# Expert-FFN input path: split the normalised rows into fp16 high and low parts before a 16-bit PE transpose, with re-placed buffers, reordered ACT/DVE/PE steps and a new share-out of the weight pieces

A Trainium2 kernel in raw Bass, reviewed for correctness before it was run.

## The reference

~~~python
import numpy as np
import jax
import jax.numpy as jnp
def _softmax(x, axis=-1):
    return jax.nn.softmax(x, axis=axis)
def _gelu(x):
    return jax.nn.gelu(x, approximate=True)
def _silu(x):
    return jax.nn.silu(x)
def _sigmoid(x):
    return jax.nn.sigmoid(x)
def _layernorm(x, axis=-1, eps=1e-05):
    m = jnp.mean(x, axis=axis, keepdims=True)
    v = jnp.var(x, axis=axis, keepdims=True)
    return (x - m) / jnp.sqrt(v + eps)
def _scatter_add(tgt, idx, src, axis=0):
    return tgt.at[idx].add(src)
def _segment_sum(src, seg, n):
    return jax.ops.segment_sum(src, seg, n)
kernel_name = 'mk_xattn_ffn_d1_seqx_r4_246e97'
def setup_inputs(seed: int=0):
    np.random.seed(seed)
    _w = jnp.asarray
    def _rec_inputs():
        import jax
        import jax.numpy as jnp
        _rk = jax.random.key(seed)
        x = -0.0003929 + 0.9999 * jax.random.normal(jax.random.fold_in(_rk, 1), (2, 1024, 256), jnp.float32)
        _lenS = 1024 - jax.random.randint(jax.random.fold_in(_rk, 7), (2,), 0, max(1, 1024 // 4) + 1, jnp.int32)
        _lenS2 = 77 - jax.random.randint(jax.random.fold_in(_rk, 8), (2,), 0, max(1, 77 // 4) + 1, jnp.int32)
        _ctx_1024P = jax.random.normal(jax.random.fold_in(_rk, 11), (2, 16, 256), jnp.float32)
        _ctx_1024c = jax.random.dirichlet(jax.random.fold_in(_rk, 511), 0.3 * jnp.ones((16,), jnp.float32), (2, 77))
        _ctx_1024t = jnp.einsum('bsk,bkd->bsd', _ctx_1024c, _ctx_1024P)
        _ctx_1024t = _ctx_1024t * jax.lax.rsqrt(jnp.mean(jnp.square(_ctx_1024t)) + 1e-12) * 0.953939
        ctx_1024 = 2.81802e-05 + 1.00001 * (_ctx_1024t + 0.3 * jax.random.normal(jax.random.fold_in(_rk, 611), (2, 77, 256), jnp.float32))
        return (x, ctx_1024)
    x, ctx_1024 = _rec_inputs()
    def _L0_xattn_setup():
        import jax, jax.numpy as jnp
        import numpy as np
        B, LQ, LKV, D = (8, 512, 512, 256)
        key = jax.random.key(seed)
        k1, k2, k3, k4, k5, k6, k7 = jax.random.split(key, 7)
        s = 1.0 / np.sqrt(D)
        return {'query': jax.random.normal(k1, (B, LQ, D), jnp.float32), 'key': jax.random.normal(k2, (B, LKV, D), jnp.float32), 'value': jax.random.normal(k3, (B, LKV, D), jnp.float32), 'Wq': jax.random.uniform(k4, (D, D), jnp.float32, -s, s), 'bq': jax.random.uniform(k5, (D,), jnp.float32, -s, s), 'Wk': jax.random.uniform(k6, (D, D), jnp.float32, -s, s), 'bk': jax.random.uniform(k7, (D,), jnp.float32, -s, s), 'scale_factor': 32, 'dropout_p': 0}
    _L0_xattn_all = _L0_xattn_setup()
    _L0_xattn_in = {k: v for k, v in _L0_xattn_all.items() if k in ('Wq', 'bq', 'Wk', 'bk')}
    del _L0_xattn_all
    def _L0_ffn_setup():
        import jax, jax.numpy as jnp
        import numpy as np
        B, S, D, E, F = (2, 512, 256, 8, 1024)
        key = jax.random.key(seed)
        ks = jax.random.split(key, 4)
        return {'hidden_states': jax.random.normal(ks[0], (B, S, D), dtype=jnp.float32), 'Wr': jax.random.normal(ks[1], (D, E), dtype=jnp.float32) * (1.0 / np.sqrt(D)), 'W1': jax.random.normal(ks[2], (E, D, F), dtype=jnp.float32) * (1.0 / np.sqrt(D)), 'b1': jnp.zeros((E, F), dtype=jnp.float32), 'W2': jax.random.normal(ks[3], (E, F, D), dtype=jnp.float32) * (1.0 / np.sqrt(F)), 'b2': jnp.zeros((E, D), dtype=jnp.float32)}
    _L0_ffn_all = _L0_ffn_setup()
    _L0_ffn_in = {k: v for k, v in _L0_ffn_all.items() if k in ('Wr', 'W1', 'b1', 'W2', 'b2')}
    del _L0_ffn_all
    return {'x': x, 'ctx_1024': ctx_1024, 'L0_xattn_Wq': _L0_xattn_in['Wq'], 'L0_xattn_bq': _L0_xattn_in['bq'], 'L0_xattn_Wk': _L0_xattn_in['Wk'], 'L0_xattn_bk': _L0_xattn_in['bk'], 'L0_ffn_Wr': _L0_ffn_in['Wr'], 'L0_ffn_W1': _L0_ffn_in['W1'], 'L0_ffn_b1': _L0_ffn_in['b1'], 'L0_ffn_W2': _L0_ffn_in['W2'], 'L0_ffn_b2': _L0_ffn_in['b2']}
def reference(x, ctx_1024, L0_xattn_Wq, L0_xattn_bq, L0_xattn_Wk, L0_xattn_bk, L0_ffn_Wr, L0_ffn_W1, L0_ffn_b1, L0_ffn_W2, L0_ffn_b2):
    import jax
    import jax.numpy as jnp
    def _L0_xattn_ref(query, key, value, Wq, bq, Wk, bk, scale_factor, dropout_p):
        import jax, jax.numpy as jnp
        import numpy as np
        B, LQ, LKV, D = (8, 512, 512, 256)
        q = jnp.einsum('bld,ed->ble', query, Wq) + bq
        k = jnp.einsum('bld,ed->ble', key, Wk) + bk
        scores = jnp.einsum('bqd,bkd->bqk', q, k) / jnp.float32(scale_factor)
        attn = jax.nn.softmax(scores, axis=-1)
        return jnp.einsum('bqk,bkd->bqd', attn, value)
    def _L0_ffn_ref(hidden_states, Wr, W1, b1, W2, b2):
        import jax, jax.numpy as jnp
        import numpy as np
        B, S, D, E, F = (2, 512, 256, 8, 1024)
        b, s, d = hidden_states.shape
        e = Wr.shape[1]
        x = hidden_states.reshape(b * s, d)
        router_logits = x @ Wr
        router_probs = jax.nn.softmax(router_logits, axis=-1)
        expert_idx = jnp.argmax(router_probs, axis=-1)
        p_max = jnp.max(router_probs, axis=-1, keepdims=True)
        def expert_mlp(w1, bb1, w2, bb2):
            h = jax.nn.gelu(x @ w1 + bb1, approximate=False)
            return h @ w2 + bb2
        outs = jax.vmap(expert_mlp)(W1, b1, W2, b2)
        onehot = jax.nn.one_hot(expert_idx, e, dtype=x.dtype)
        next_states = jnp.einsum('te,etd->td', onehot, outs)
        out = p_max * next_states
        return out.reshape(b, s, d)
    x = x + _L0_xattn_ref(_layernorm(x, axis=-1), ctx_1024, ctx_1024, L0_xattn_Wq, L0_xattn_bq, L0_xattn_Wk, L0_xattn_bk, 32, 0)
    x = x + _L0_ffn_ref(_layernorm(x, axis=-1), L0_ffn_Wr, L0_ffn_W1, L0_ffn_b1, L0_ffn_W2, L0_ffn_b2)
    return x
_drawn_inputs = setup_inputs
def setup_inputs(seed=0):
    import zlib
    import numpy as np
    out = dict(_drawn_inputs(seed))
    spreads = {'L0_ffn_b1': (0.0, 0.352), 'L0_ffn_b2': (0.0, 0.1)}
    factors = {'L0_xattn_bq': 7.953, 'L0_xattn_bk': 8.0}
    for name, (base, spread) in spreads.items():
        noise = np.random.default_rng([zlib.crc32(name.encode()), seed]).standard_normal(out[name].shape)
        drawn = base * np.exp(spread * noise) if base else spread * noise
        out[name] = jnp.asarray(drawn.astype(out[name].dtype))
    for name, factor in factors.items():
        out[name] = (out[name] * factor).astype(out[name].dtype)
    return out
~~~

## The kernel before

This version passed the check below.

Parts that the change does not touch are left out, as marked.

~~~python
from contextlib import ExitStack
import concourse.bass as bass
from concourse import mybir
ALU = mybir.AluOpType
ACT = mybir.ActivationFunctionType
AXX = mybir.AxisListType.X
F32 = mybir.dt.float32
F16 = mybir.dt.float16
I32 = mybir.dt.int32
P = 128
D = 256
KD = D // P
B, S = 2, 1024
CTX = 77
E, F = 8, 1024
FC = F // P
TOKENS = B * S
TILES = TOKENS // P
TPB = S // P
GT = 4
GROUPS = TILES // GT
SLOTS = (TOKENS + E * (P - 1)) // P
MIN_SLOTS = TOKENS // P
IN_USE, IN_TIME = SLOTS, SLOTS + 1
ST = SLOTS + 2
ROW = D + 4
MEAN, RSTD, PMAX = D, D + 1, D + 2
EPS = 1e-5
ATT_SCALE = 1.0 / 32.0
XS = 64.0
WS = 64.0
HS = 16.0
WE = 2 * KD * F
PIECE = 1024
PIECES = E * 4
RING = 6
LATE_RING = 4
FAR = 8192.0
def build(nc, x, ctx, wq, bq, wk, bk, wr, w1, b1, w2, b2, out):
    assert SLOTS >= E and (TOKENS + 1) < FAR
    with ExitStack() as stack:
        def sb(name, shape, dt=F32):
            return stack.enter_context(nc.sbuf_tensor(name, shape, dt))
        def sem(name):
            return stack.enter_context(nc.semaphore(name))
        scratch = nc.dram_tensor("token_rows", [TOKENS + 1, ROW], F32, kind="Internal").ap()
        w1_pair = sb("w1_pair", [P, E * WE], F16)
        w2_pair = sb("w2_pair", [P, E * WE], F16)
        stage = sb("stage", [P, LATE_RING, PIECE])
        b2_rep = sb("b2_rep", [P, E * D])
        b1_T = sb("b1_T", [P, E * FC])
        gathered = sb("gathered", [P, SLOTS * ROW])
        xT = [gathered[:, g * 1024:(g + 1) * 1024].rearrange("p (k n) -> p k n", k=KD) for g in range(GROUPS)]
        probs = gathered[:, 4096:4096 + GT * 80].rearrange("p (j c) -> p j c", j=GT)
        wq_sb = gathered[:, 4416:4928].rearrange("p (k d) -> p k d", k=KD)
        wk_sb = gathered[:, 4928:5440].rearrange("p (k d) -> p k d", k=KD)
        row_onehot = gathered[:, 4416:5440].bitcast(F16).rearrange("p (t r) -> p t r", t=TILES)
        wkT = gathered[:, 5440:5952].rearrange("p (k d) -> p k d", k=KD)
        scaled = gathered[:, 5440:5440 + GT * CTX].rearrange("p (j c) -> p j c", j=GT)
        rows = sb("rows", [P, TILES, ROW])
        rows_flat = rows[:, :, :].rearrange("p t r -> p (t r)")
        h = rows_flat[:, 0:F]
        xs = [rows_flat[:, F + i * D:F + (i + 1) * D] for i in range(2)]
        x_hi = [rows_flat[:, F + 2 * D + i * P:F + 2 * D + (i + 1) * P].bitcast(F16) for i in range(2)]
        x_lo = [rows_flat[:, F + 3 * D + i * P:F + 3 * D + (i + 1) * P].bitcast(F16) for i in range(2)]
        h_hi = [rows_flat[:, 2048 + i * 512:2560 + i * 512].bitcast(F16) for i in range(2)]
        h_lo = [rows_flat[:, 3072 + i * 512:3584 + i * 512].bitcast(F16) for i in range(2)]
        ident = sb("ident", [P, P])
        before = sb("before", [P, P], F16)
        ones16 = sb("ones16", [P, P], F16)
        ones8 = sb("ones8", [P, E])
        iota_r = sb("iota_r", [P, P], F16)
        iota_s = sb("iota_s", [P, ST], I32)
        token1 = sb("token1", [P, TILES])
        rev = sb("rev", [P, E])
        steps128 = sb("steps128", [P, TILES - 1])
        not_first = sb("not_first", [P, E * TILES])
        neg_half = sb("neg_half", [P, GT])
        neg_mean = gathered[:, 3816:3944]
        zero_row = sb("zero_row", [1, ROW])
        ctx_sb = sb("ctx_sb", [CTX, B, D + E])
        ctxT = gathered[:, 3072:3380].rearrange("p (k c) -> p k c", k=KD)
        kT = gathered[:, 3380:3688].rearrange("p (k c) -> p k c", k=KD)
        qkT = sb("qkT", [P, KD, B, CTX + E])
        qbias = sb("qbias", [P, B * CTX])
        wq_stats = sb("wq_stats", [P, KD, 6])
        wq_mean = sb("wq_mean", [P, KD, 2])
        logit_x = sb("logit_x", [P, TILES, E])
        logits = sb("logits", [P, TILES, E])
        bq_sb = sb("bq_sb", [P, KD])
        bk_sb = sb("bk_sb", [P, KD])
        b1_sb = gathered[0:E * FC, 3688:3688 + P]
        wr_sb = sb("wr_sb", [P, KD, E])
        probsT = sb("probsT", [P, GT * P])
        stats = sb("stats", [P, GT, 6])
        smax = sb("smax", [P, GT])
        nbias = sb("nbias", [P, GT])
# ... lines 98 to 105 left out
        lsum = sb("lsum", [P, TPB])
        chosen = sb("chosen", [P, E, TILES], F16)
        upto = gathered[:, 4096:4224]
        place = gathered[:, 4224:4352]
        more = sb("more", [P, E, TILES - 1])
        extra = sb("extra", [P, E])
        last = sb("last", [P, E])
        base = sb("base", [P, E])
        pos = sb("pos", [P, TILES], I32)
        pos_row = sb("pos_row", [P, TILES], I32)
        pos_rowf = sb("pos_rowf", [P, TILES])
        pos_slot = sb("pos_slot", [P, TILES], I32)
        slot_eq = gathered[:, 0:TILES * ST // 2].bitcast(F16).rearrange("p (t s) -> p t s", t=TILES)
        done_e = sb("done_e", [1, ST, E])
        slot_ef = sb("slot_ef", [1, ST])
# ... lines 121 to 129 left out
        out_sb = [probsT[:, i * D:(i + 1) * D] for i in range(2)]
        y_sb = sb("y_sb", [P, D])
        psum = stack.enter_context(nc.psum_tensor("psum", [P, 8, 512], F32))
        bank = [psum[:, i, :] for i in range(8)]
        ps_xT = [bank[0], bank[1]]
        ps_pT = bank[2]
        ps_sc = bank[3].rearrange("p (j c) -> p j c", j=GT)
        ps_att = psum[:, 4:4 + GT, 0:D + E]
        ps_rank = bank[3][:, 128:256]
        ps_total = bank[3][:, 256:384]
        ps_inv = bank[3][:, 384:384 + ST]
        ps_h = [[bank[0], bank[1]], [bank[2], bank[3]]]
        ps_x = [bank[4][:, 0:D], bank[6][:, 0:D]]
        ps_y = [bank[5], bank[7]]
        ctx_in, wk_in, wq_in, small_in, b1_in, b2_in = (sem(n) for n in (
            "ctx_in", "wk_in", "wq_in", "small_in", "b1_in", "b2_in"))
        x_in = [sem(f"x_in{g}") for g in range(GROUPS)]
        piece_in = [sem(f"piece_in{r}") for r in range(RING)]
        rows_out = [sem(f"rows_out{b}") for b in range(B)]
        zero_out = sem("zero_out")
        filled, consts = sem("filled"), sem("consts")
        setup_T, setup_TC, setup_k, setup_kC, setup_q, setup_qC = (sem(n) for n in (
            "setup_T", "setup_TC", "setup_k", "setup_kC", "setup_q", "setup_qC"))
        wq_centred, wr_mean_ready, wr_centred, ctx_wr_ready, ctx_wr_copied = (sem(n) for n in (
            "wq_centred", "wr_mean_ready", "wr_centred", "ctx_wr_ready", "ctx_wr_copied"))
        piece_hi = sem("piece_hi")
        lo_by_dve, lo_by_pool, piece_scaled = sem("lo_by_dve"), sem("lo_by_pool"), sem("piece_scaled")
        var_ready, rstd_ready, xT_ready, xT_copied = (sem(n) for n in (
            "var_ready", "rstd_ready", "xT_ready", "xT_copied"))
        score_ready, nbias_ready, exp_ready, probs_ready, pT_ready, pT_copied, att_ready, x1_ready = (
            sem(n) for n in ("score_ready", "nbias_ready", "exp_ready", "probs_ready", "pT_ready", "pT_copied",
                             "att_ready", "x1_ready"))
        logits_ready = sem("logits_ready")
        ldiff_ready, lexp_ready, rows_ready, chosen_ready, rank_ready = (sem(n) for n in (
            "ldiff_ready", "lexp_ready", "rows_ready", "chosen_ready", "rank_ready"))
        slot_ready, onehot_ready, onehot_by_pool, inv_ready, index_ready, table_ready = (sem(n) for n in (
            "slot_ready", "onehot_ready", "onehot_by_pool", "inv_ready", "index_ready", "table_ready"))
        dve_step = sem("dve_step")
        got = [sem(f"got{i}") for i in range(AHEAD)]
        landed = sem("landed")
        stored = [sem(f"stored{i}") for i in range(2)]
        xs_ready, fT_ready, xhi_ready, xlo_ready, mm1_ready, gelu_ready = (sem(n) for n in (
            "xs_ready", "fT_ready", "xhi_ready", "xlo_ready", "mm1_ready", "gelu_ready"))
        hhi_ready, hlo_ready, mm2_ready, y_ready, out_ready = (sem(n) for n in (
            "hhi_ready", "hlo_ready", "mm2_ready", "y_ready", "out_ready"))
        y_half = sem("y_half")
        x_v = x.rearrange("b (p i j) d -> b i p j d", p=P, j=GT)
        rows_v = scratch[1:TOKENS + 1, :].rearrange("(b p j) r -> b p j r", b=B, p=P)
        out_rows = out.rearrange("b s d -> (b s) d")
        def place_of(i):
            if i >= EARLY_PIECES:
                return (i - EARLY_PIECES) % LATE_RING
            if i in POOL_PIECES:
                return LATE_RING + POOL_PIECES.index(i) % (RING - LATE_RING)
            return sum(n not in POOL_PIECES for n in range(i)) % LATE_RING
        def before_in_place(i):
            return max((n for n in range(i) if place_of(n) == place_of(i)), default=None)
        def piece_views(i):
            at = place_of(i)
# ... lines 189 to 197 left out
            at = e * WE + (kind - 2) * 2 * PIECE
            pair = w2_pair[:, at:at + 2 * PIECE].rearrange("p (c t d) -> p c t d", t=2, d=D)
            return src, place.rearrange("p (c d) -> p c d", d=D), pair[:, :, 0, :], pair[:, :, 1, :]
        def wait_split(engine, i):
            if i in POOL_PIECES:
                engine.wait_ge(lo_by_pool, POOL_PIECES.index(i) + 1)
            else:
                engine.wait_ge(lo_by_dve, sum(n not in POOL_PIECES for n in range(i + 1)))
        def wait_lo(engine, i):
            by_pool = sum(1 for n in range(i + 1) if n in POOL_PIECES)
            if by_pool:
                engine.wait_ge(lo_by_pool, by_pool)
            if i + 1 - by_pool:
                engine.wait_ge(lo_by_dve, i + 1 - by_pool)
        STATS = [("x", g) for g in range(GROUPS)] + [("x1", g) for g in range(GROUPS)]
        seq_of = {key: n for n, key in enumerate(STATS)}
        block = stack.enter_context(nc.Block())
        def slot_offsets(table, engine, width):
            _, values = nc.values_load_multi_w_load_instructions(
                table[0:1, 0:ST], engines=[engine], min_val=0, max_val=(E - 1) * width,
                skip_runtime_bounds_check_because="the table is clamped to the last expert where it is written")
            return values[:SLOTS], values[IN_USE], values[IN_TIME]
        def steps_in_use(engine, in_use, step, last_step):
            def from_step(s):
# ... lines 222 to 233 left out
        def _(sp):
# ... lines 235 to 275 left out
            with sp.If(in_time > len(LATE_FIRST) - 1):
                for s in range(AHEAD, SLOTS):
                    if s - AHEAD < len(more):
                        load_piece(more[s - AHEAD])
                    relay(s)
            with sp.Else():
                for i in more:
                    load_piece(i)
                for s in range(AHEAD, SLOTS):
                    relay(s)
        @block.gpsimd
        def _(pool):
            pool.memset(zero_row[:, :], 0.0)
            pool.memset(ident[:, :], 0.0)
            pool.memset(before[:, :], 1.0)
            pool.memset(not_first[:, :], 1.0)
            pool.memset(ones16[:, :], 1.0)
            pool.memset(neg_mean, -1.0 / D)
            pool.memset(ones8[:, :], 1.0)
            pool.memset(neg_half[:, :], -0.5).then_inc(filled, 1)
            pool.wait_ge(filled, 1)
            pool.affine_select(out=ident[:, :], in_=ident[:, :], pattern=[[-1, P]], compare_op=ALU.not_equal,
                               fill=1.0, base=0, channel_multiplier=1).then_inc(consts, 1)
            pool.affine_select(out=before[:, :], in_=before[:, :], pattern=[[1, P]], compare_op=ALU.is_gt,
                               fill=0.0, base=0, channel_multiplier=-1)
            nf = not_first[:, :].rearrange("p (e t) -> p e t", e=E)
            pool.affine_select(out=nf, in_=nf, pattern=[[0, E], [1, TILES]], compare_op=ALU.is_gt,
                               fill=0.0, base=0, channel_multiplier=0)
            pool.iota(iota_r[:, :], pattern=[[1, P]], base=0, channel_multiplier=0,
                      allow_small_or_imprecise_dtypes=True)
            pool.iota(iota_s[:, :], pattern=[[1, ST]], base=0, channel_multiplier=0)
            pool.iota(token1[:, :].rearrange("p (b j) -> p b j", b=B), pattern=[[S, B], [1, TPB]], base=1,
                      channel_multiplier=TPB, allow_small_or_imprecise_dtypes=True)
            pool.iota(late_first[:, :], pattern=[[4, len(LATE_FIRST)]], base=LATE_FIRST[0], channel_multiplier=0,
                      allow_small_or_imprecise_dtypes=True)
            pool.iota(rev[:, :], pattern=[[-1, E]], base=E, channel_multiplier=0,
                      allow_small_or_imprecise_dtypes=True)
            pool.iota(steps128[:, :], pattern=[[P, TILES - 1]], base=P, channel_multiplier=0,
                      allow_small_or_imprecise_dtypes=True).then_inc(consts, 1)
            pieces = list(POOL_PIECES)
            def split(n):
                for _ in range(min(n, len(pieces))):
                    i = pieces.pop(0)
                    _, st, hi, lo = piece_views(i)
                    pool.wait_ge(piece_hi, i + 1)
                    pool.tensor_tensor(lo, st, hi, ALU.subtract).then_inc(lo_by_pool, 1)
            for n, (_, g) in enumerate(STATS):
                pool.wait_ge(var_ready, n + 1)
                pool.tensor_tensor(rows[:, g * GT:(g + 1) * GT, RSTD], rows[:, g * GT:(g + 1) * GT, RSTD],
                                   neg_half[:, :], ALU.pow).then_inc(rstd_ready, 1)
                split(SPLIT_POOL[n])
            def gather(s):
                pool.indirect_dma_start(
# ... lines 329 to 332 left out
            for t in range(DVE_ONEHOTS, TILES):
                pool.tensor_scalar(row_onehot[:, t, :], iota_r[:, :], pos_rowf[:, t:t + 1], token1[:, t:t + 1],
                                   ALU.is_equal, ALU.mult).then_inc(onehot_by_pool, 1)
            pool.wait_ge(index_ready, 2)
            pool.wait_ge(zero_out, 16)
# ... lines 338 to 363 left out
        def _(act):
            def copy_xT(g):
                act.wait_ge(xT_ready, g + 1)
                for k in range(KD):
                    ins = nc.scalar.copy(xT[g][:, k, :], ps_xT[k][:, :])
                ins.then_inc(xT_copied, 1)
            def split_hi(i):
                _, st, hi, _ = piece_views(i)
                act.wait_ge(piece_in[place_of(i)], 16 * sum(place_of(n) == place_of(i) for n in range(i + 1)))
                if i in POOL_PIECES:
                    nc.scalar.activation(st, st, ACT.Copy, scale=WS).then_inc(piece_scaled, 1)
                    act.wait_ge(piece_scaled, POOL_PIECES.index(i) + 1)
                    nc.scalar.activation(hi, st, ACT.Copy).then_inc(piece_hi, 1)
                else:
                    nc.scalar.activation(hi, st, ACT.Copy, scale=WS).then_inc(piece_hi, 1)
            todo = list(range(EARLY_PIECES))
            def split(n):
                for _ in range(min(n, len(todo))):
                    split_hi(todo.pop(0))
            act.wait_ge(setup_T, 1)
            nc.scalar.copy(wkT[:, 0, :], bank[0][:, 0:D])
            nc.scalar.copy(wkT[:, 1, :], bank[1][:, 0:D])
            for b in range(B):
                nc.scalar.copy(ctxT[:, :, b * CTX:(b + 1) * CTX],
                               bank[2][:, b * 2 * CTX:(b + 1) * 2 * CTX].rearrange("p (k c) -> p k c", k=KD))
            act.wait_ge(setup_T, 2)
            nc.scalar.copy(b1_T[:, :], bank[3][:, 0:E * FC]).then_inc(setup_TC, 1)
            act.wait_ge(setup_k, 1)
            act.wait_ge(small_in, 48)
            for k in range(KD):
                ins = nc.scalar.activation(kT[:, k, :], bank[5][:, k * B * CTX:(k + 1) * B * CTX], ACT.Identity,
# ... lines 395 to 397 left out
            split(FIRST_ACT[0])
            act.wait_ge(setup_q, 1)
            for k in range(KD):
                nc.scalar.copy(qkT[:, k, :, 0:CTX], bank[7][:, k * B * CTX:(k + 1) * B * CTX]
                               .rearrange("p (b c) -> p b c", b=B))
            nc.scalar.copy(qbias[:, :], bank[6][:, 0:B * CTX]).then_inc(setup_qC, 1)
            act.wait_ge(ctx_wr_ready, 1)
            nc.scalar.copy(ctx_sb[:, :, D:D + E], bank[5][0:CTX, 0:B * E].rearrange("c (b e) -> c b e", e=E)
                           ).then_inc(ctx_wr_copied, 1)
            def exps(g):
                act.wait_ge(nbias_ready, g + 1)
                if g:
                    act.wait_ge(pT_ready, g)
                for j in range(GT):
                    ins = nc.scalar.activation(probs[:, j, 0:CTX], scaled[:, j, :], ACT.Exp,
                                               bias=nbias[:, j:j + 1], scale=ATT_SCALE,
                                               accum_out=ssum[:, g * GT + j:g * GT + j + 1])
                ins.then_inc(exp_ready, 1)
            def copy_pT(g):
                act.wait_ge(pT_ready, g + 1)
                if g:
                    act.wait_ge(att_ready, g)
                nc.scalar.copy(probsT[0:CTX, :], ps_pT[0:CTX, :]).then_inc(pT_copied, 1)
            def logit_exp(b):
                act.wait_ge(ldiff_ready, b + 1)
                nc.scalar.activation(lexp[:, :, :], lscaled[:, :, :], ACT.Exp).then_inc(lexp_ready, 1)
            split(FIRST_ACT[1])
            copy_xT(1)
            for g in range(GROUPS):
                exps(g)
                if g + 2 < GROUPS:
                    copy_xT(g + 2)
                if g == GROUPS - 1:
                    logit_exp(0)
                split(SPLIT_ACT[g][0])
                copy_pT(g)
                split(SPLIT_ACT[g][1])
            split(len(todo))
            logit_exp(1)
            def x_high(s):
                q = s % 2
                act.wait_ge(fT_ready, s + 1)
                if s >= 2:
                    act.wait_ge(mm1_ready, 2 * s - 2)
                nc.scalar.activation(x_hi[q], ps_x[q], ACT.Copy, scale=XS).then_inc(xhi_ready, 1)
            def gelus(s, half):
                q = s % 2
                act.wait_ge(mm1_ready, 2 * s + half + 1)
                if s >= 1:
                    act.wait_ge(hlo_ready, 2 * s - 1 + half)
                for c in range(half * 4, half * 4 + 4):
                    ins = nc.scalar.activation(h[:, c * P:(c + 1) * P], ps_h[q][half][:, (c % 4) * P:(c % 4 + 1) * P],
                                               ACT.Gelu, bias=b1_T[:, bass.ds(b1_at[s] + c, 1)],
                                               scale=1.0 / (XS * WS))
                ins.then_inc(gelu_ready, 1)
            act.wait_ge(chosen_ready, 2)
            nc.scalar.activation(nbias[:, 0:1], nbias[:, 1:2], ACT.Gelu)
            act.wait_ge(table_ready, 1)
            b1_at, in_use, in_time = slot_offsets(slot_b1, mybir.EngineType.Activation, FC)
            x_high(0)
            x_high(1)
            gelus(0, 0)
            def step(s):
                gelus(s, 1)
                if s + 2 < SLOTS:
                    x_high(s + 2)
                gelus(s + 1, 0)
            def step_and_split(s):
                step(s)
                if EARLY_PIECES + s < PIECES:
                    split_hi(EARLY_PIECES + s)
            with act.If(in_time > len(LATE_FIRST) - 1):
                steps_in_use(act, in_use, step_and_split, lambda s: gelus(s, 1))
            with act.Else():
                for i in range(EARLY_PIECES, PIECES):
                    split_hi(i)
                steps_in_use(act, in_use, step, lambda s: gelus(s, 1))
        @block.tensor
        def _(pe):
            def mm(o, lhsT, rhs, start, stop):
                return nc.tensor.matmul(o, lhsT, rhs, start=start, stop=stop)
            def transposes(g):
                pe.wait_ge(x_in[g], 16)
# ... lines 481 to 484 left out
                for k in range(KD):
                    for j in range(GT):
                        ins = nc.tensor.transpose(ps_xT[k][:, j * P:(j + 1) * P],
                                                  rows[:, g * GT + j, k * P:(k + 1) * P], ident[:, :])
                ins.then_inc(xT_ready, 1)
            pe.wait_ge(consts, 1)
            pe.wait_ge(wk_in, 16)
            for k in range(KD):
                for m in range(KD):
                    nc.tensor.transpose(bank[k][:, m * P:(m + 1) * P], wk_sb[:, m, k * P:(k + 1) * P], ident[:, :])
            pe.wait_ge(ctx_in, 16)
            for b in range(B):
                for k in range(KD):
                    at = (b * KD + k) * CTX
                    ins = nc.tensor.transpose(bank[2][:, at:at + CTX], ctx_sb[:, b, k * P:(k + 1) * P],
                                              ident[0:CTX, 0:CTX])
            ins.then_inc(setup_T, 1)
            pe.wait_ge(b1_in, 16)
            nc.tensor.transpose(bank[3][:, 0:E * FC], b1_sb, ident[0:E * FC, 0:E * FC]).then_inc(setup_T, 1)
            pe.wait_ge(small_in, 48)
            for k in range(KD):
# ... lines 506 to 540 left out
            def probs_T(g):
# ... lines 542 to 544 left out
                for j in range(GT):
                    ins = nc.tensor.transpose(ps_pT[0:CTX, j * P:(j + 1) * P], probs[:, j, 0:CTX], ident[:, :])
                ins.then_inc(pT_ready, 1)
            def attend(g):
# ... lines 549 to 569 left out
            chosen_all = chosen[:, :, :].rearrange("p e t -> p (e t)")
            mm(ps_rank, before[:, :], chosen_all, True, True)
            mm(ps_total, ones16[:, :], chosen_all, True, True).then_inc(rank_ready, 1)
            pe.wait_ge(slot_ready, 2)
            for t in range(TILES):
                if t < DVE_ONEHOTS:
                    pe.wait_ge(onehot_ready, t + 1)
                else:
                    pe.wait_ge(onehot_by_pool, t + 1 - DVE_ONEHOTS)
                ins = mm(ps_inv, row_onehot[:, t, :], slot_eq[:, t, :], t == 0, t == TILES - 1)
            ins.then_inc(inv_ready, 1)
            def slot_T(s):
                q = s % 2
                pe.wait_ge(xs_ready, s + 1)
                if s >= 2:
                    pe.wait_ge(xlo_ready, s - 1)
                for k in range(KD):
                    ins = nc.tensor.transpose(ps_x[q][:, k * P:(k + 1) * P], xs[q][:, k * P:(k + 1) * P], ident[:, :])
                ins.then_inc(fT_ready, 1)
            def w1_at(at, lo, k, c):
                return w1_pair[:, bass.ds(at + (lo * KD * F + k * F + c * P), P)]
            def w2_at(at, c, n):
                return w2_pair[:, bass.ds(at + c * 2 * D, n * D)]
            def addresses(after, this, c):
                if after is not None:
                    for k in range(KD):
                        for lo in range(2):
                            pe.lower_ap(w1_at(after, lo, k, c), for_matmul_weights=True)
                if this is not None:
                    pe.lower_ap(w2_at(this, c - 1, 2))
            def layer1(s, c):
                q = s % 2
                if c == 0:
                    pe.wait_ge(xlo_ready, s + 1)
                    if s == 0:
                        wait_lo(pe, EARLY_PIECES - 1)
                    if s in LATE_FIRST:
                        wait_split(pe, EARLY_PIECES + 4 * LATE_FIRST.index(s) + 3)
                if c % 4 == 0 and s >= 2:
                    pe.wait_ge(gelu_ready, 2 * s - 3 + c // 4)
                o = ps_h[q][c // 4][:, (c % 4) * P:(c % 4 + 1) * P]
                terms = [(lo, v, k) for k in range(KD) for lo, v in ((1, x_hi[q]), (0, x_lo[q]), (0, x_hi[q]))]
                for n, (lo, v, k) in enumerate(terms):
                    ins = mm(o, w1_at(w_at[s], lo, k, c), v[:, k * P:(k + 1) * P], n == 0, n == len(terms) - 1)
                if c % 4 == 3:
                    ins.then_inc(mm1_ready, 1)
# ... lines 616 to 634 left out
            def step(s):
                for c in range(FC + 1):
                    addresses(w_at[s + 1] if c < FC else None, w_at[s] if c else None, c)
                    if c < FC:
                        layer1(s + 1, c)
                    if c == 1 and s + 2 < SLOTS:
                        slot_T(s + 2)
                    if c:
# ... lines 643 to 649 left out
        def _(dve):
# ... lines 651 to 673 left out
            def scale_scores(g):
# ... lines 675 to 686 left out
                link(nc.vector.reduce_max(smax[:, :], scaled, AXX))
                nc.vector.tensor_scalar(nbias[:, :], smax[:, :], -ATT_SCALE, None, ALU.mult).then_inc(nbias_ready, 1)
            def normalise(g):
                dve.wait_ge(exp_ready, g + 1)
# ... lines 691 to 718 left out
            def scale_logits(b):
# ... lines 720 to 723 left out
                nc.vector.tensor_tensor(lscaled[:, :, :], ldiff[:, :, :],
                                        rows[:, tiles, RSTD:RSTD + 1].to_broadcast([P, TPB, E]),
                                        ALU.mult).then_inc(ldiff_ready, 1)
            def largest_prob(b):
                tiles = slice(b * TPB, (b + 1) * TPB)
# ... lines 729 to 785 left out
            scale_logits(1)
            link(nc.vector.scalar_tensor_tensor(base[:, :], last[:, :], -1.0, extra[:, :], ALU.add, ALU.subtract))
            place3 = place[:, :].rearrange("p (e t) -> p e t", e=E)
            link(nc.vector.scalar_tensor_tensor(place3, base[:, :].unsqueeze(2).to_broadcast([P, E, TILES]), float(P),
                                                place3, ALU.mult, ALU.add))
            link(nc.vector.tensor_tensor(place3, place3, chosen[:, :, :], ALU.mult))
            with nc.allow_low_precision(reason="a sum of integers below 2^24, one of them not zero"):
                link(nc.vector.reduce_sum(pos[:, :], place3.rearrange("p e t -> p t e"), AXX))
# ... lines 794 to 800 left out
            for t in range(DVE_ONEHOTS):
                nc.vector.tensor_scalar(row_onehot[:, t, :], iota_r[:, :], pos_rowf[:, t:t + 1], token1[:, t:t + 1],
                                        ALU.is_equal, ALU.mult).then_inc(onehot_ready, 1)
            link(nc.vector.tensor_tensor(done_e[:, :, :], last[0:1, :].unsqueeze(1).to_broadcast([1, ST, E]),
                                         iota_s[0:1, :].unsqueeze(2).to_broadcast([1, ST, E]), ALU.is_le))
# ... lines 806 to 809 left out
            for table, width in ((slot_w, WE), (slot_b1, FC), (slot_b2, D)):
                nc.vector.tensor_scalar(table[:, 0:SLOTS], slot_ef[:, 0:SLOTS], float(E - 1), float(width),
                                        ALU.min, ALU.mult)
                nc.vector.tensor_copy(table[:, IN_USE:IN_USE + 1], last[0:1, E - 1:E])
                ins = nc.vector.tensor_copy(table[:, IN_TIME:ST], in_time_f[:, :])
            ins.then_inc(table_ready, 1)
            dve.wait_ge(inv_ready, 1)
            nc.vector.tensor_copy(from_row[:, :], ps_inv).then_inc(index_ready, 1)
            link(nc.vector.tensor_scalar(empty[:, :], ps_inv, 0.0, FAR, ALU.is_equal, ALU.mult))
            nc.vector.scalar_tensor_tensor(to_row[:, :], ps_inv, -1.0, empty[:, :], ALU.add, ALU.add
                                           ).then_inc(index_ready, 1)
            def col(s, c, n=1):
                return gathered[:, s * ROW + c:s * ROW + c + n]
            def slot_norm(s):
                dve.wait_ge(landed, s + 1)
                if s >= 2:
                    dve.wait_ge(fT_ready, s - 1)
                nc.vector.tensor_scalar(xs[s % 2], col(s, 0, D), col(s, MEAN), col(s, RSTD),
                                        ALU.subtract, ALU.mult).then_inc(xs_ready, 1)
            def x_low(s):
                dve.wait_ge(xhi_ready, s + 1)
                nc.vector.scalar_tensor_tensor(x_lo[s % 2], ps_x[s % 2], XS, x_hi[s % 2], ALU.mult, ALU.subtract
                                               ).then_inc(xlo_ready, 1)
            def h_split(s, half):
                q, part = s % 2, slice(half * F // 2, (half + 1) * F // 2)
                dve.wait_ge(gelu_ready, 2 * s + half + 1)
                if s >= 2:
                    dve.wait_ge(mm2_ready, s - 1)
                nc.vector.tensor_scalar(h_hi[q][:, part], h[:, part], HS, None, ALU.mult).then_inc(hhi_ready, 1)
                dve.wait_ge(hhi_ready, 2 * s + half + 1)
                nc.vector.scalar_tensor_tensor(h_lo[q][:, part], h[:, part], HS, h_hi[q][:, part],
                                               ALU.mult, ALU.subtract).then_inc(hlo_ready, 1)
            def finish(s):
                q = s % 2
                if s >= 1:
                    dve.wait_ge(out_ready, s)
                dve.wait_ge(mm2_ready, s + 1)
                nc.vector.scalar_tensor_tensor(y_sb[:, :], ps_y[q][:, 0:D], 1.0 / (HS * WS),
                                               b2_rep[:, bass.ds(b2_at[s], D)], ALU.mult, ALU.add).then_inc(y_half, 1)
                dve.wait_ge(y_half, s + 1)
                nc.vector.scalar_tensor_tensor(y_sb[:, :], ps_y[q][:, D:2 * D], 1.0 / (HS * WS), y_sb[:, :],
                                               ALU.mult, ALU.add).then_inc(y_ready, 1)
                dve.wait_ge(y_ready, s + 1)
                if s >= 2:
                    dve.wait_ge(stored[q], 16 * (s // 2))
                nc.vector.scalar_tensor_tensor(out_sb[q], y_sb[:, :], col(s, PMAX), col(s, 0, D),
                                               ALU.mult, ALU.add).then_inc(out_ready, 1)
            dve.wait_ge(b2_in, 16)
            dve.wait_ge(table_ready, 1)
            b2_at, in_use, in_time = slot_offsets(slot_b2, mybir.EngineType.DVE, D)
            slot_norm(0)
            slot_norm(1)
            x_low(0)
            x_low(1)
            slot_norm(2)
            h_split(0, 0)
            def step(s, late=False):
                h_split(s, 1)
                if s + 2 < SLOTS:
                    x_low(s + 2)
                if s >= 1:
                    finish(s - 1)
                h_split(s + 1, 0)
                if s + 3 < SLOTS:
                    slot_norm(s + 3)
                if late and EARLY_PIECES + s < PIECES:
                    split_lo(EARLY_PIECES + s)
            def last_step(s):
                h_split(s, 1)
                finish(s - 1)
                finish(s)
            with dve.If(in_time > len(LATE_FIRST) - 1):
                steps_in_use(dve, in_use, lambda s: step(s, late=True), last_step)
            with dve.Else():
                for i in range(EARLY_PIECES, PIECES):
                    split_lo(i)
                steps_in_use(dve, in_use, step, last_step)
POOL_PIECES = (3, 8, 13, 18)
SPLIT_POOL = (0, 0, 1, 1, 1, 1, 0, 0)
LATE_FIRST = (5, 9, 13)
LATE_PIECES = 4 * len(LATE_FIRST)
EARLY_PIECES = PIECES - LATE_PIECES
FIRST_ACT = (1, 5)
FIRST_DVE = (1, 1)
SPLIT_ACT = ((2, 2), (2, 2), (2, 2), (0, 2))
SPLIT_DVE = ((2, 2), (2, 2), (2, 2), (0, 2))
LOAD_X_AFTER = (1, 2, 3)
DVE_ONEHOTS = 12
AHEAD = 4
_INS = ["x", "ctx_1024", "L0_xattn_Wq", "L0_xattn_bq", "L0_xattn_Wk", "L0_xattn_bk", "L0_ffn_Wr", "L0_ffn_W1",
        "L0_ffn_b1", "L0_ffn_W2", "L0_ffn_b2"]
def kernel(**inputs):
    import numpy as _np
    import concourse.bacc as _bacc
    from concourse import mybir as _mybir
    from concourse.bass_utils import run_bass_kernel_spmd as _run
    nc = _bacc.Bacc("TRN2", target_bir_lowering=False, num_devices=1)
    arrays, args = {}, []
    for name in _INS:
        a = _np.ascontiguousarray(inputs[name])
        arrays[f"in_{name}_dram"] = a
        args.append(nc.dram_tensor(f"in_{name}_dram", a.shape, _mybir.dt.from_np(a.dtype), kind="ExternalInput").ap())
    args.append(nc.dram_tensor("out_0_dram", (B, S, D), F32, kind="ExternalOutput").ap())
# ... lines 913 to 916 left out
~~~

## The change

Each slot's normalised rows are scaled and split into fp16 high and low halves while tokens are still on partitions. PE then does four fp16 transposes in place of two fp32 ones, and ACT moves the transposed pair from PSUM to SBUF in a single copy. `xs` becomes a single buffer, the second row pair reuses `qkT`, and a new semaphore `xT_pair_copied` hands the pair to layer 1. The Pool engine takes five early weight pieces instead of four, which relieves the Vector engine.

~~~diff
--- before.py
+++ after.py
@@ -59,14 +59,16 @@
         scaled = gathered[:, 5440:5440 + GT * CTX].rearrange("p (j c) -> p j c", j=GT)
         rows = sb("rows", [P, TILES, ROW])
         rows_flat = rows[:, :, :].rearrange("p t r -> p (t r)")
         h = rows_flat[:, 0:F]
-        xs = [rows_flat[:, F + i * D:F + (i + 1) * D] for i in range(2)]
-        x_hi = [rows_flat[:, F + 2 * D + i * P:F + 2 * D + (i + 1) * P].bitcast(F16) for i in range(2)]
-        x_lo = [rows_flat[:, F + 3 * D + i * P:F + 3 * D + (i + 1) * P].bitcast(F16) for i in range(2)]
+        xs = rows_flat[:, F:F + D]
+        x_pair = [rows_flat[:, F + (2 + i) * D:F + (3 + i) * D].bitcast(F16) for i in range(2)]
+        x_hi = [pair[:, 0:D] for pair in x_pair]
+        x_lo = [pair[:, D:2 * D] for pair in x_pair]
         h_hi = [rows_flat[:, 2048 + i * 512:2560 + i * 512].bitcast(F16) for i in range(2)]
         h_lo = [rows_flat[:, 3072 + i * 512:3584 + i * 512].bitcast(F16) for i in range(2)]
         ident = sb("ident", [P, P])
+        ident16 = sb("ident16", [P, P], F16)
         before = sb("before", [P, P], F16)
         ones16 = sb("ones16", [P, P], F16)
         ones8 = sb("ones8", [P, E])
         iota_r = sb("iota_r", [P, P], F16)
@@ -81,8 +83,10 @@
         ctx_sb = sb("ctx_sb", [CTX, B, D + E])
         ctxT = gathered[:, 3072:3380].rearrange("p (k c) -> p k c", k=KD)
         kT = gathered[:, 3380:3688].rearrange("p (k c) -> p k c", k=KD)
         qkT = sb("qkT", [P, KD, B, CTX + E])
+        x_rows = [rows_flat[:, F + D:F + 2 * D].bitcast(F16),
+                  qkT[:, :, :, :].rearrange("p k b c -> p (k b c)")[:, 0:D].bitcast(F16)]
         qbias = sb("qbias", [P, B * CTX])
         wq_stats = sb("wq_stats", [P, KD, 6])
         wq_mean = sb("wq_mean", [P, KD, 2])
         logit_x = sb("logit_x", [P, TILES, E])
@@ -138,9 +142,9 @@
         ps_rank = bank[3][:, 128:256]
         ps_total = bank[3][:, 256:384]
         ps_inv = bank[3][:, 384:384 + ST]
         ps_h = [[bank[0], bank[1]], [bank[2], bank[3]]]
-        ps_x = [bank[4][:, 0:D], bank[6][:, 0:D]]
+        ps_x = [bank[4].bitcast(F16)[:, 0:2 * D], bank[6].bitcast(F16)[:, 0:2 * D]]
         ps_y = [bank[5], bank[7]]
         ctx_in, wk_in, wq_in, small_in, b1_in, b2_in = (sem(n) for n in (
             "ctx_in", "wk_in", "wq_in", "small_in", "b1_in", "b2_in"))
         x_in = [sem(f"x_in{g}") for g in range(GROUPS)]
@@ -172,8 +176,9 @@
             "xs_ready", "fT_ready", "xhi_ready", "xlo_ready", "mm1_ready", "gelu_ready"))
         hhi_ready, hlo_ready, mm2_ready, y_ready, out_ready = (sem(n) for n in (
             "hhi_ready", "hlo_ready", "mm2_ready", "y_ready", "out_ready"))
         y_half = sem("y_half")
+        xT_pair_copied = sem("xT_pair_copied")
         x_v = x.rearrange("b (p i j) d -> b i p j d", p=P, j=GT)
         rows_v = scratch[1:TOKENS + 1, :].rearrange("(b p j) r -> b p j r", b=B, p=P)
         out_rows = out.rearrange("b s d -> (b s) d")
         def place_of(i):
@@ -287,16 +292,19 @@
         def _(pool):
             pool.memset(zero_row[:, :], 0.0)
             pool.memset(ident[:, :], 0.0)
             pool.memset(before[:, :], 1.0)
+            pool.memset(ident16[:, :], 0.0)
             pool.memset(not_first[:, :], 1.0)
             pool.memset(ones16[:, :], 1.0)
             pool.memset(neg_mean, -1.0 / D)
             pool.memset(ones8[:, :], 1.0)
             pool.memset(neg_half[:, :], -0.5).then_inc(filled, 1)
             pool.wait_ge(filled, 1)
             pool.affine_select(out=ident[:, :], in_=ident[:, :], pattern=[[-1, P]], compare_op=ALU.not_equal,
                                fill=1.0, base=0, channel_multiplier=1).then_inc(consts, 1)
+            pool.affine_select(out=ident16[:, :], in_=ident16[:, :], pattern=[[-1, P]], compare_op=ALU.not_equal,
+                               fill=1.0, base=0, channel_multiplier=1)
             pool.affine_select(out=before[:, :], in_=before[:, :], pattern=[[1, P]], compare_op=ALU.is_gt,
                                fill=0.0, base=0, channel_multiplier=-1)
             nf = not_first[:, :].rearrange("p (e t) -> p e t", e=E)
             pool.affine_select(out=nf, in_=nf, pattern=[[0, E], [1, TILES]], compare_op=ALU.is_gt,
@@ -434,13 +442,17 @@
                 split(SPLIT_ACT[g][1])
             split(len(todo))
             logit_exp(1)
             def x_high(s):
-                q = s % 2
+                act.wait_ge(xs_ready, s + 1)
+                if s >= 2:
+                    act.wait_ge(fT_ready, s - 1)
+                nc.scalar.activation(x_rows[s % 2][:, 0:D], xs, ACT.Copy, scale=XS).then_inc(xhi_ready, 1)
+            def copy_pair(s):
                 act.wait_ge(fT_ready, s + 1)
                 if s >= 2:
                     act.wait_ge(mm1_ready, 2 * s - 2)
-                nc.scalar.activation(x_hi[q], ps_x[q], ACT.Copy, scale=XS).then_inc(xhi_ready, 1)
+                nc.scalar.copy(x_pair[s % 2], ps_x[s % 2]).then_inc(xT_pair_copied, 1)
             def gelus(s, half):
                 q = s % 2
                 act.wait_ge(mm1_ready, 2 * s + half + 1)
                 if s >= 1:
@@ -455,13 +467,18 @@
             act.wait_ge(table_ready, 1)
             b1_at, in_use, in_time = slot_offsets(slot_b1, mybir.EngineType.Activation, FC)
             x_high(0)
             x_high(1)
+            copy_pair(0)
+            copy_pair(1)
+            x_high(2)
             gelus(0, 0)
             def step(s):
                 gelus(s, 1)
                 if s + 2 < SLOTS:
-                    x_high(s + 2)
+                    copy_pair(s + 2)
+                if s + 3 < SLOTS:
+                    x_high(s + 3)
                 gelus(s + 1, 0)
             def step_and_split(s):
                 step(s)
                 if EARLY_PIECES + s < PIECES:
@@ -578,14 +595,14 @@
                     pe.wait_ge(onehot_by_pool, t + 1 - DVE_ONEHOTS)
                 ins = mm(ps_inv, row_onehot[:, t, :], slot_eq[:, t, :], t == 0, t == TILES - 1)
             ins.then_inc(inv_ready, 1)
             def slot_T(s):
-                q = s % 2
-                pe.wait_ge(xs_ready, s + 1)
+                pe.wait_ge(xlo_ready, s + 1)
                 if s >= 2:
-                    pe.wait_ge(xlo_ready, s - 1)
-                for k in range(KD):
-                    ins = nc.tensor.transpose(ps_x[q][:, k * P:(k + 1) * P], xs[q][:, k * P:(k + 1) * P], ident[:, :])
+                    pe.wait_ge(xT_pair_copied, s - 1)
+                for n in range(2 * KD):
+                    ins = nc.tensor.transpose(ps_x[s % 2][:, n * P:(n + 1) * P],
+                                              x_rows[s % 2][:, n * P:(n + 1) * P], ident16[:, :])
                 ins.then_inc(fT_ready, 1)
             def w1_at(at, lo, k, c):
                 return w1_pair[:, bass.ds(at + (lo * KD * F + k * F + c * P), P)]
             def w2_at(at, c, n):
@@ -599,9 +616,9 @@
                     pe.lower_ap(w2_at(this, c - 1, 2))
             def layer1(s, c):
                 q = s % 2
                 if c == 0:
-                    pe.wait_ge(xlo_ready, s + 1)
+                    pe.wait_ge(xT_pair_copied, s + 1)
                     if s == 0:
                         wait_lo(pe, EARLY_PIECES - 1)
                     if s in LATE_FIRST:
                         wait_split(pe, EARLY_PIECES + 4 * LATE_FIRST.index(s) + 3)
@@ -821,16 +838,14 @@
             def col(s, c, n=1):
                 return gathered[:, s * ROW + c:s * ROW + c + n]
             def slot_norm(s):
                 dve.wait_ge(landed, s + 1)
-                if s >= 2:
-                    dve.wait_ge(fT_ready, s - 1)
-                nc.vector.tensor_scalar(xs[s % 2], col(s, 0, D), col(s, MEAN), col(s, RSTD),
+                nc.vector.tensor_scalar(xs, col(s, 0, D), col(s, MEAN), col(s, RSTD),
                                         ALU.subtract, ALU.mult).then_inc(xs_ready, 1)
             def x_low(s):
                 dve.wait_ge(xhi_ready, s + 1)
-                nc.vector.scalar_tensor_tensor(x_lo[s % 2], ps_x[s % 2], XS, x_hi[s % 2], ALU.mult, ALU.subtract
-                                               ).then_inc(xlo_ready, 1)
+                nc.vector.scalar_tensor_tensor(x_rows[s % 2][:, D:2 * D], xs, XS, x_rows[s % 2][:, 0:D],
+                                               ALU.mult, ALU.subtract).then_inc(xlo_ready, 1)
             def h_split(s, half):
                 q, part = s % 2, slice(half * F // 2, (half + 1) * F // 2)
                 dve.wait_ge(gelu_ready, 2 * s + half + 1)
                 if s >= 2:
@@ -856,23 +871,21 @@
                                                ALU.mult, ALU.add).then_inc(out_ready, 1)
             dve.wait_ge(b2_in, 16)
             dve.wait_ge(table_ready, 1)
             b2_at, in_use, in_time = slot_offsets(slot_b2, mybir.EngineType.DVE, D)
-            slot_norm(0)
-            slot_norm(1)
-            x_low(0)
-            x_low(1)
-            slot_norm(2)
+            for s in range(3):
+                slot_norm(s)
+                x_low(s)
             h_split(0, 0)
             def step(s, late=False):
+                if s + 3 < SLOTS:
+                    slot_norm(s + 3)
                 h_split(s, 1)
-                if s + 2 < SLOTS:
-                    x_low(s + 2)
                 if s >= 1:
                     finish(s - 1)
+                if s + 3 < SLOTS:
+                    x_low(s + 3)
                 h_split(s + 1, 0)
-                if s + 3 < SLOTS:
-                    slot_norm(s + 3)
                 if late and EARLY_PIECES + s < PIECES:
                     split_lo(EARLY_PIECES + s)
             def last_step(s):
                 h_split(s, 1)
@@ -883,17 +896,17 @@
             with dve.Else():
                 for i in range(EARLY_PIECES, PIECES):
                     split_lo(i)
                 steps_in_use(dve, in_use, step, last_step)
-POOL_PIECES = (3, 8, 13, 18)
-SPLIT_POOL = (0, 0, 1, 1, 1, 1, 0, 0)
+POOL_PIECES = (2, 6, 10, 14, 18)
+SPLIT_POOL = (0, 1, 1, 1, 1, 1, 0, 0)
 LATE_FIRST = (5, 9, 13)
 LATE_PIECES = 4 * len(LATE_FIRST)
 EARLY_PIECES = PIECES - LATE_PIECES
 FIRST_ACT = (1, 5)
 FIRST_DVE = (1, 1)
 SPLIT_ACT = ((2, 2), (2, 2), (2, 2), (0, 2))
-SPLIT_DVE = ((2, 2), (2, 2), (2, 2), (0, 2))
+SPLIT_DVE = ((2, 1), (2, 2), (2, 2), (0, 2))
 LOAD_X_AFTER = (1, 2, 3)
 DVE_ONEHOTS = 12
 AHEAD = 4
 _INS = ["x", "ctx_1024", "L0_xattn_Wq", "L0_xattn_bq", "L0_xattn_Wk", "L0_xattn_bk", "L0_ffn_Wr", "L0_ffn_W1",
~~~

## The check

The check is the build for the chip, then a run in the instruction-level simulator with its race detector on. The run must end, and the outputs must be finite and agree with the reference within bounds. The ways it can end:

A. it passes
B. a data race: two accesses to the same memory (SBUF, PSUM or DRAM) that nothing orders, a PSUM bank conflict among them
C. a semaphore race: a wait that different increments can meet, or an increment or clear that is not ordered with a wait and can change what the wait sees
D. deadlock or hang: instructions wait on each other for ever, whether the build finds the cycle, the simulator stops, or the run times out
E. NaN or inf turns up in an output or on the way
F. wrong values: finite, but they differ from the reference by more than the check allows
G. a read of memory that was never written or still holds another tile's data, or an access out of bounds
H. the build refuses the kernel: no space, an operand or instruction that the hardware rules do not allow, or a check of the builder such as low-precision accumulation
I. the chip stops the program with an error

## The review, before the run

**`xs`, now one buffer.** DVE `slot_norm(s)` writes it; ACT `x_high(s)` and DVE `x_low(s)` read it.
- `x_high` waits `xs_ready >= s+1`, and `x_low` waits `xhi_ready >= s+1`. This orders DVE's own read after its write through ACT.
- The next `slot_norm` follows `x_low` in DVE order, so ACT's read is finished by then.
- What remains is DVE's own read followed by its own overwrite. In the loop, `h_split(s+1, 0)` sits between them and waits on DVE's own `hhi_ready`.
- In the prelude `for s in range(3)`, nothing but `landed` separates `x_low(0)` from `slot_norm(1)`. It is a write after a read on one in-order engine, with no stale value possible from a late write. However, `finish` guards the same pattern on `y_sb` with `out_ready`. **This place deserves the least trust.**

**`x_rows[s%2]`.** ACT writes the high half after `fT_ready >= s-1`, when `slot_T(s-2)` is done. DVE writes the low half after `xhi_ready`. PE reads after `xlo_ready >= s+1`, which implies both halves.
- `x_rows[1]` takes 256 of the 340 floats per partition in `qkT`. PE's last read of `qkT` comes before the rank matmuls, hence before `table_ready` and `x_high(1)`.
- The `rows` ranges are 1024–1280, 1280–1536 and 1536–2048. They are disjoint and end where `h_hi` begins.

**PSUM banks 4 and 6.** PE writes after `xT_pair_copied >= s-1`, and ACT reads after `fT_ready >= s+1`. Four unit-step fp16 transposes of 128 columns fill all 512 elements. Input, identity and output are all fp16. The bytes match the old fp32 range, and `ps_y` is in other banks.

**`x_pair`.** `copy_pair(s)` waits `mm1_ready >= 2s-2`, which is all of `layer1(s-2)`. `layer1(s)` waits `xT_pair_copied >= s+1`. Column order is hi k0, hi k1, lo k0, lo k1, which matches `x_hi` and `x_lo`.

**Liveness.**
- Prelude: `x_high(2)` needs `fT_ready >= 1`, and `copy_pair(1)` needs `slot_T(1)`. Neither needs `x_low(2)`.
- Step s: `slot_norm(s+3)` precedes everything DVE waits for. `x_high(s+3)` needs it and `copy_pair(s+2)`, whose `slot_T(s+2)` uses `x_low(s+2)` from the previous step. No cycle.
- `slot_norm(s+3)` now comes before `finish(s-1)`. A gather of slot s+3 issued only after store s-1 would deadlock, and the Pool tail is not shown. The separate `landed` relay suggests gathers run ahead of stores.
- In the late branch, assuming the unseen `more` starts at piece 24, the load before `relay(s+3)` needs piece 19+s split. DVE does that at the end of step s-1, still in time.
- The tail guards `s + 3 < SLOTS` agree on ACT and DVE.

**Weight pieces.** There are 15 non-pool early pieces, and DVE splits 2+13. The pool list and `SPLIT_POOL` both total 5.
- Places are 2→4, 6→5, 10→4, 14→5, 18→4. Pieces 20–23 follow 16, 17, 19 and 15, and the counts come from `before_in_place` and `wait_split`.
- Pool waits for `piece_hi` 3, 7, 11, 15 and 19 at STATS entries 1–5. ACT reaches each without a later `rstd_ready`.

**Constants.** `ident16` is cleared before `filled` and selected before the second `consts` increment. It reaches PE by the same route as `before`.

**Space.** `ident16` adds 256 bytes per partition. The visible tensors plus guesses for the hidden ones come to about 207 KiB, against the roughly 208 KiB usable that the Trainium skill's SBUF page gives. This is tight, but the reuse of `qkT` shows the author was counting.

**Numerics.** The split arithmetic is unchanged, and fp16 data passes a fp16 transpose exactly. Empty slots gather the zero row, so no NaN arises.

Chances: A 63%, B 17%, C 1%, D 9%, E 1%, F 2%, G 1%, H 5%, I 1%.

Forecast: A

## The result

The version failed with a data race.

~~~text
RaceCondition: Single-core race (core 0)
WRITE(rows) without proper synchronization with prior op READ(rows) which is DVE instruction #200, but this WRITE is only synchronized with DVE instructions through #199.
Prior Instruction I-11528 : DVE TensorScalarPtr wait:S[xhi_ready]>=1 out=[dt.float16@rows_set+2816:[[8320, 128], [1, 256]]] in=[dt.float32@rows_set+1024:[[4160, 128], [1, 256]], 64, dt.float16@rows_set+2560:[[8320, 128], [1, 256]]] op0=AluOpType.mult reverse0=False op1=AluOpType.subtract reverse1=False apply_transpose=False is_tensor_scalar_addr=False is_scalar_tensor_tensor=True is_tensor_tensor_scan=False negate_second_output=False  update:S[xlo_ready]++1
Current Instruction I-11530 : DVE TensorScalarPtr wait:S[landed]>=2 out=[dt.float32@rows_set+1024:[[4160, 128], [1, 256]]] in=[dt.float32@gathered_set+260:[[5980, 128], [1, 256]], dt.float32@gathered_set+516:[[5980, 128], [1, 1]], dt.float32@gathered_set+517:[[5980, 128], [1, 1]]] op0=AluOpType.subtract reverse0=False op1=AluOpType.mult reverse1=False apply_transpose=False is_tensor_scalar_addr=False is_scalar_tensor_tensor=False is_tensor_tensor_scan=False negate_second_output=False  update:S[xs_ready]++1
~~~

## The repair

A later version passed the same check. Against the failing version:

~~~diff
--- before.py
+++ after.py
@@ -833,18 +833,20 @@
             dve.wait_ge(inv_ready, 1)
             nc.vector.tensor_copy(from_row[:, :], ps_inv).then_inc(index_ready, 1)
             link(nc.vector.tensor_scalar(empty[:, :], ps_inv, 0.0, FAR, ALU.is_equal, ALU.mult))
             nc.vector.scalar_tensor_tensor(to_row[:, :], ps_inv, -1.0, empty[:, :], ALU.add, ALU.add
                                            ).then_inc(index_ready, 1)
             def col(s, c, n=1):
                 return gathered[:, s * ROW + c:s * ROW + c + n]
             def slot_norm(s):
                 dve.wait_ge(landed, s + 1)
+                if s:
+                    dve.wait_ge(xlo_ready, s)
                 nc.vector.tensor_scalar(xs, col(s, 0, D), col(s, MEAN), col(s, RSTD),
                                         ALU.subtract, ALU.mult).then_inc(xs_ready, 1)
             def x_low(s):
                 dve.wait_ge(xhi_ready, s + 1)
                 nc.vector.scalar_tensor_tensor(x_rows[s % 2][:, D:2 * D], xs, XS, x_rows[s % 2][:, 0:D],
                                                ALU.mult, ALU.subtract).then_inc(xlo_ready, 1)
             def h_split(s, half):
                 q, part = s % 2, slice(half * F // 2, (half + 1) * F // 2)
                 dve.wait_ge(gelu_ready, 2 * s + half + 1)
~~~

## Why

The fault is a write after a read on one engine, with no semaphore wait that orders the two. The change makes `xs` a single buffer, `xs = rows_flat[:, F:F + D]`, and makes DVE one of its readers. `x_low(s)` used to read `ps_x[s % 2]` and now reads `xs`. In the version before, no DVE instruction printed above read `xs`. PE read it, and `slot_norm` waited on `fT_ready` before using one of the two buffers again. The change drops that wait and puts nothing in its place.

The addresses in the message identify both instructions.

- **Prior instruction.** It reads fp32 at `rows_set+1024`, 256 elements, which is `xs` since F = 1024 and D = 256. It also reads fp16 at 2560, which is `x_rows[0][:, 0:D]` (1280 fp32 words counted as fp16). It waits `S[xhi_ready]>=1`, so s + 1 = 1 and it is `x_low(0)`.
- **Current instruction.** It writes fp32 at `rows_set+1024`. Its inputs are `gathered_set+260`, +516 and +517. These are s * ROW, plus MEAN = 256 and RSTD = 257, with ROW = 260 and s = 1. It waits `S[landed]>=2`, so it is `slot_norm(1)`.

The prelude runs them one after the other:

`for s in range(3):`
`slot_norm(s)`
`x_low(s)`

`x_low(0)` waited for ACT's `x_high(0)`, which waited for `xs_ready >= 1` from `slot_norm(0)`. DVE therefore knows that `slot_norm(0)` has completed. This fits the tool's "through #199" if #199 is `slot_norm(0)`, which the message does not name. Nothing tells DVE that #200, `x_low(0)`, has completed. The wait on `landed` concerns the gathered rows, and by the tool's account it does not cover `x_low(0)`. For this pair, program order on DVE did not count as ordering for the detector.

The repair adds two lines to `slot_norm`:

`if s:`
`dve.wait_ge(xlo_ready, s)`

Each `x_low` raises `xlo_ready` by one, so the value s means `x_low(0)` to `x_low(s-1)` have completed. That orders DVE's own read before the overwrite. It also covers ACT's read, because `x_low(s-1)` waited `xhi_ready >= s`.

The wait cannot deadlock on itself. In DVE order, `x_low(s-1)` precedes `slot_norm(s)` in the prelude. In the loop, `x_low(s+2)` is issued in step s-1 (or in the prelude for s = 0), and `slot_norm(s+3)` opens step s.

This is a real ordering edge, not a suppressed report. The diff between the failing and the passing version contains nothing else. So the fp16 transposes, the `qkT` reuse, `ident16`, the `copy_pair` handshake and the new `POOL_PIECES` share-out all pass the check as written.

Two points stay open. The run stopped at the first pair, so whether `x_low(1)` against `slot_norm(2)` would also be reported is not run; by the code it has the same gap. In the loop, `h_split(s + 1, 0)` waits on DVE's own `hhi_ready` after `x_low(s + 3)`. That may already have ordered the later pairs, and this too is not run separately. The repair covers every s from 1 in any case.

## On a chip

Nothing shown establishes harm on a chip. The Trainium skill's "VectorE: DVE Perf Modes" page measures stale data for a read after a write between consecutive Vector instructions with no semaphore, and says the pipeline drain is no visibility fence, but it measures no write after a read between two instructions. With an in-order engine the earlier reader may well have consumed its inputs first, so the objection could be the checker's alone; no run shown decides it.

## The review in hindsight

The review found the exact pair and called it the place of least trust: "nothing but `landed` separates `x_low(0)` from `slot_norm(1)`". It named the cause and then chose A, with 17% on B.

The step that went wrong is "It is a write after a read on one in-order engine, with no stale value possible from a late write." This asks whether the silicon would give wrong data. The check asks whether something orders the two accesses. The review assumed that DVE program order would satisfy the detector.

The code pointed the other way. For s >= 1, `finish` begins with `dve.wait_ge(out_ready, s)`, where `out_ready` is raised by DVE's own last read of `y_sb`, before DVE overwrites `y_sb`. That is a same-engine wait for a write after a read. The review cited this guard and did not draw the conclusion. The version before offered no passing example of the unguarded pattern on `xs`, since its two `xs` buffers were read by PE and not by any DVE line printed.

The liveness, PSUM, layout and piece-count checks were borne out: the repaired version passes with those parts unchanged.

## What to carry to other kernels

When a change gives a buffer a new reader, list every writer and reader again, including pairs on one engine. Under this race detector, program order on DVE did not order this read before the later overwrite; a wait on the reader's completion did. A same-engine wait elsewhere in the kernel, such as the one on `out_ready` in `finish`, is a sign of what the check expects. Look at the prelude separately from the loop, because waits between two accesses in the loop body may be missing there.
